# A change to a kernel

A Trainium2 kernel in Tile for eight cores. Each change is traced through the code before it is run; then its result is given, and at the end why.

## The inputs

From the reference program:

~~~python
kernel_name = 'mk_decoder_postln_d1_seqx_r4_0fdf3f'
~~~

The reference program's inputs, by name, type and shape, before any split over the cores:

~~~text
x: bfloat16 [8, 512, 256]
ctx_512: bfloat16 [8, 1024, 128]
L0_attn_W_qkv: bfloat16 [256, 3072]
L0_attn_RF: bfloat16 [16, 64, 64]
L0_attn_W_out: bfloat16 [1024, 256]
L0_attn_b_out: bfloat16 [256]
L0_xattn_Wk: bfloat16 [256, 256]
L0_xattn_bk: bfloat16 [256]
L0_xattn_Wq: bfloat16 [256, 256]
L0_xattn_bq: bfloat16 [256]
L0_xattn_Wv: bfloat16 [256, 256]
L0_xattn_bv: bfloat16 [256]
L0_xattn_Wck: bfloat16 [128, 256]
L0_xattn_bck: bfloat16 [256]
L0_xattn_Wcq: bfloat16 [256, 256]
L0_xattn_bcq: bfloat16 [256]
L0_xattn_Wcv: bfloat16 [128, 256]
L0_xattn_bcv: bfloat16 [256]
L0_xattn_Wp: bfloat16 [256, 256]
L0_xattn_bp: bfloat16 [256]
L0_ffn_gate_w: bfloat16 [8, 256]
L0_ffn_gate_b: bfloat16 [8]
L0_ffn_w1: bfloat16 [8, 1024, 256]
L0_ffn_b1: bfloat16 [8, 1024]
L0_ffn_w2: bfloat16 [8, 256, 1024]
L0_ffn_b2: bfloat16 [8, 256]
~~~

## The kernel

This version passes the check below.

~~~python
from concourse import mybir
import concourse.bass as bass
from concourse.masks import make_identity
BF = mybir.dt.bfloat16
F32 = mybir.dt.float32
U32 = mybir.dt.uint32
I32 = mybir.dt.int32
ET = mybir.EngineType
AF = mybir.ActivationFunctionType
OP = mybir.AluOpType
AX = mybir.AxisListType
PSUM = bass.MemoryType.PSUM
def input_shard_spec():
    C = ("core_a", "core_b", "hbm")
    return {"x": (C, None, None), "ctx_512": (C, None, None)}
def kernel(tc, ins, outs):
    nc = tc.nc
    I = {k.replace("L0_", ""): v for k, v in ins.items()}
    V, S, G, T, SY = nc.vector, nc.scalar, nc.gpsimd, nc.tensor, nc.sync
    CH = [(0, 256), (256, 256)]
    DENSE = 1024
    with (
        tc.tile_pool(name="c", bufs=1) as cp,
        tc.tile_pool(name="w2", bufs=2) as wk,
        tc.tile_pool(name="pp", bufs=8) as ppool,
        tc.tile_pool(name="xp", bufs=3) as xpool,
        tc.tile_pool(name="sh", bufs=1) as shp,
        tc.tile_pool(name="psA", bufs=3, space=PSUM) as psA,
        tc.tile_pool(name="psP", bufs=1, space=PSUM) as psP,
        tc.tile_pool(name="psB", bufs=1, space=PSUM) as psB,
    ):
        def ct(shape, dt=BF, name=None):
            return cp.tile(shape, dt, name=name)
        def big():
            return psA.tile([128, 1024], F32, name="big")
        roomy = [True]
        def ff(dt=F32):
            sh = [128, 512] if dt == F32 else [128, 1024]
            if roomy[0]:
                return psA.tile(sh, dt, name="wide", tag="big")
            return psB.tile(sh, dt, name="one", tag="sm")
        def ffb():
            return ff(BF)
        def sm():
            return psB.tile([128, 512], F32, name="sm")
        def smb():
            return psB.tile([128, 1024], BF, name="smb", tag="sm")
        warm = cp.tile([128, 512], BF, name="warm")
        V.memset(warm[:], 0.0)
        rfbd = cp.tile([128, 8, 128], BF, name="rfbd", tag="rf")
        V.memset(rfbd[:], 0.0)
        W = I["attn_W_qkv"]
        wkT = shp.tile([128, 8, 256], BF, name="wkT", tag="s0")
        wqT = shp.tile([128, 8, 256], BF, name="wqT", tag="s1")
        SY.dma_start_transpose(out=wkT[:], in_=W[:, 1024:2048])
        rf = I["attn_RF"].rearrange("(j t) d r -> t d j r", t=2)
        SY.dma_start(out=rfbd[0:64, :, 0:64], in_=rf[0])
        SY.dma_start(out=rfbd[64:128, :, 64:128], in_=rf[1])
        xT = ct([128, 2, 512], name="xT")
        SY.dma_start_transpose(out=xT[:], in_=I["x"][0])
        xtok = ct([128, 4, 256], name="xtok")
        SY.dma_start(out=xtok[:], in_=I["x"][0].rearrange("(t p) d -> p t d", p=128))
        SY.dma_start_transpose(out=wqT[:], in_=W[:, 0:1024])
        wva = shp.tile([128, 2, 1024], BF, name="wva", tag="s2")
        SY.dma_start(out=wva[:], in_=W.rearrange("(k p) n -> p k n", p=128)[:, :, 2048:3072])
        wout = shp.tile([128, 8, 256], BF, name="wout", tag="s3")
        SY.dma_start(out=wout[:], in_=I["attn_W_out"].rearrange("(j p) n -> p j n", p=128))
        ctxT = ct([128, 1024], name="ctxT")
        SY.dma_start_transpose(out=ctxT[:].rearrange("p (o n) -> p o n", o=1), in_=I["ctx_512"][0])
        def bcast_row(name, n=256):
            t = ct([128, n], name="bc_" + name)
            G.dma_start(out=t[:], in_=I[name][None, :].to_broadcast([128, n]))
            return t
        def wload(name, kk):
            t = ct([128, kk, 256], name="w_" + name)
            SY.dma_start(out=t[:], in_=I[name].rearrange("(k p) n -> p k n", p=128))
            return t
        wck_, wcv_ = wload("xattn_Wck", 1), wload("xattn_Wcv", 1)
        wq_, wcq_, wk_, wv_ = wload("xattn_Wq", 2), wload("xattn_Wcq", 2), wload("xattn_Wk", 2), wload("xattn_Wv", 2)
        wp_ = wload("xattn_Wp", 2)
        bout = bcast_row("attn_b_out")
        brow = cp.tile([1, 3, 16, 32], BF, name="brow", tag="brw")
        V.memset(brow[:], 0.0)
        for (nm, si, o) in (("bck", 2, 16), ("bq", 0, 0), ("bcq", 0, 16), ("bk", 1, 0)):
            G.dma_start(out=brow[0:1, si, :, o:o + 16], in_=I["xattn_" + nm].rearrange("(o h d) -> o h d", o=1, d=16))
        bcvB, bvB, bpB = bcast_row("xattn_bcv"), bcast_row("xattn_bv"), bcast_row("xattn_bp")
        hsel = ct([16, 8, 128], name="hsel")
        G.memset(hsel[:], 1.0)
        G.affine_select(out=hsel[:], in_=hsel[:], compare_op=OP.is_ge, fill=0.0, base=0,
                        pattern=[[128, 8], [1, 128]], channel_multiplier=-64)
        G.affine_select(out=hsel[:], in_=hsel[:], compare_op=OP.is_ge, fill=0.0, base=63,
                        pattern=[[-128, 8], [-1, 128]], channel_multiplier=64)
        ident = ct([128, 128], name="ident")
        make_identity(nc, ident[:])
        causal = ct([128, 2, 128], name="causal")
        V.memset(causal[:], 1.0)
        G.affine_select(out=causal[:], in_=causal[:], compare_op=OP.is_ge, fill=0.0, base=0,
                        pattern=[[0, 2], [1, 128]], channel_multiplier=-1)
        ones = ct([128, 16], name="ones")
        V.memset(ones[:], 1.0)
        cst = ct([128, 4], F32, name="cst")
        V.memset(cst[:, 0:1], -0.5)
        ltri = ct([128, 128], name="ltri")
        V.memset(ltri[:], 1.0)
        G.affine_select(out=ltri[:], in_=ltri[:], compare_op=OP.is_gt, fill=0.0, base=0,
                        pattern=[[1, 128]], channel_multiplier=-1)
        allone = ct([128, 128], name="allone")
        V.memset(allone[:], 1.0)
        iotaw = ct([128, 256], name="iotaw")
        G.iota(iotaw[:], pattern=[[1, 256]], base=0, channel_multiplier=0, allow_small_or_imprecise_dtypes=True)
        iota8 = ct([128, 8], F32, name="iota8")
        G.iota(iota8[:], pattern=[[1, 8]], base=0, channel_multiplier=0, allow_small_or_imprecise_dtypes=True)
        gbB = bcast_row("ffn_gate_b", 8)
        gw = ct([8, 256], name="gw")
        G.dma_start(out=gw[:], in_=I["ffn_gate_w"][:, :])
        b2r = ct([8, 256], name="b2r")
        G.dma_start(out=b2r[:], in_=I["ffn_b2"][:, :])
        w1T, w2T = [None] * 8, [None] * 8
        def expert_loads():
            late = {5: ("s2", "s6"), 6: ("s3", "s4")}
            for e in range(8):
                if e in late:
                    w1T[e] = shp.tile([128, 2, 1024], BF, name="w1T%d" % e, tag=late[e][0])
                    w2T[e] = shp.tile([128, 8, 256], BF, name="w2T%d" % e, tag=late[e][1])
                elif e == 7:
                    wt7 = shp.tile([128, 2, 8, 256], BF, name="wt7", tag="s5")
                    w1T[e] = wt7[:, 0].rearrange("p (k a) b -> p k (a b)", k=2)
                    w2T[e] = wt7[:, 1]
                else:
                    w1T[e] = ct([128, 2, 1024], name="w1T%d" % e)
                    w2T[e] = ct([128, 8, 256], name="w2T%d" % e)
                SY.dma_start_transpose(out=w1T[e][:] if e < 7 else w1T[e], in_=I["ffn_w1"][e])
                SY.dma_start_transpose(out=w2T[e][:] if e < 7 else w2T[e], in_=I["ffn_w2"][e])
        wfk = shp.tile([128, 2, 1024], BF, name="wfk", tag="s4")
        wfq = shp.tile([128, 2, 1024], BF, name="wfq", tag="s6")
        phik = shp.tile([128, 4, 1024], BF, name="phik", tag="s5")
        phiq = shp.tile([128, 8, 512], BF, name="phiq", tag="s7")
        xb = ct([128, 4, 256], F32, name="xb")
        ks = ct([128, 8, 2], name="ks")
        V.memset(ks[:], 0.0)
        kvbd = cp.tile([128, 8, 128], BF, name="kvbd", tag="kvbd")
        V.memset(kvbd[:], 0.0)
        def burn(ps, cols):
            while cols > 0:
                n = min(cols, 512)
                T.matmul(ps[:, 0:n], warm[:, 0:128], warm[:, 0:n], start=True, stop=True)
                cols -= n
        def burn_pv(cols):
            burn(psP.tile([128, 512], F32, name="bn", tag="pv"), cols)
        def phik_tile(t, act):
            ps = big()
            for hf in range(2):
                for kk in range(2):
                    T.matmul(ps[:, hf * 512:hf * 512 + 512], xT[:, kk, t * 128:t * 128 + 128],
                             wfk[:, kk, hf * 512:hf * 512 + 512], start=kk == 0, stop=kk == 1)
            evac(act, phik[:, t], ps[:], True)
        def evac(act, dst, src, relu=False):
            if act:
                S.activation(dst, src, AF.Relu if relu else AF.Copy)
            elif relu:
                V.tensor_scalar(dst, src, 0.0, None, OP.max)
            else:
                V.tensor_copy(dst, src)
        def fuse(dst, wT, kk, act):
            ps = big()
            for j in range(8):
                T.matmul(ps[:, j * 128:j * 128 + 128], wT[:, j, kk * 128:kk * 128 + 128], rfbd[:, j, :], start=True, stop=True)
            evac(act, dst[:, kk], ps[:])
        def phiq_unit(jj, act):
            ps = big()
            for u in range(2):
                for kk in range(2):
                    T.matmul(ps[:, u * 512:u * 512 + 512], wfq[:, kk, (2 * jj + u) * 128:(2 * jj + u) * 128 + 128],
                             xT[:, kk, :], start=kk == 0, stop=kk == 1)
            evac(act, phiq[:, 2 * jj:2 * jj + 2], ps[:].rearrange("p (j n) -> p j n", j=2), True)
        def kct_unit(g, hf, ps, act):
            T.matmul(ps[:], wckp[:].rearrange("p h z -> p (h z)")[:, g * 128:g * 128 + 128],
                     ctxT[:, hf * 512:hf * 512 + 512], start=True, stop=True)
            if act:
                S.activation(KCT[:, g, hf * 512:hf * 512 + 512], ps[:], AF.Identity, bias=bcol[:, 2, g:g + 1])
            else:
                V.tensor_scalar(KCT[:, g, hf * 512:hf * 512 + 512], ps[:], bcol[:, 2, g:g + 1], None, OP.add)
        def vc_unit(k2, ps):
            for u in range(2):
                T.matmul(ps[:, u * 256:u * 256 + 256], ctxT[:, (k2 * 2 + u) * 128:(k2 * 2 + u) * 128 + 128], wcv_[:, 0, :], start=True, stop=True)
            S.copy(VC[:, k2 * 2:k2 * 2 + 2, :, 0:16], ps[:].rearrange("p (u h d) -> p u h d", u=2, d=16))
        def pvb():
            return psP.tile([128, 512], F32, name="pvx", tag="pv")
        def norm_mm():
            ps = ff()
            for t in range(4):
                for j in range(8):
                    T.matmul(ps[:, t * 16 + 2 * j:t * 16 + 2 * j + 2], phiq[:, j, t * 128:t * 128 + 128], ks[:, j, :],
                             start=True, stop=True)
            nrm = ct([128, 64], F32, name="nrm")
            V.tensor_scalar(nrm[:], ps[:, 0:64], 1e-6, None, OP.add)
            recb = ct([128, 64], name="recb")
            with nc.allow_low_precision("normaliser reciprocal rounded to bf16 as a matmul operand"):
                V.reciprocal(recb[:], nrm[:])
            return recb
        def x1_tile(t):
            ps = ff()
            for j in range(8):
                T.matmul(ps[:, 0:256], phiq[:, j, t * 128:t * 128 + 128], gm[0][:, j, :], start=j == 0, stop=j == 7)
            r = wk.tile([128, 256], F32, name="r1")
            V.tensor_tensor(r[:], ps[:, 0:256], xb[:, t], OP.add)
            mu, rs = stats(r[:], "a")
            x1b = wk.tile([128, 256], BF, name="x1b")
            V.tensor_scalar(x1b[:], r[:], mu, rs, OP.subtract, OP.mult)
            x1f = wk.tile([128, 256], F32, name="x1f")
            G.tensor_scalar(x1f[:], r[:], mu, rs, OP.subtract, OP.mult)
            G.tensor_tensor(x1p[:, t], x1f[:], bpB2[:], OP.add)
            return x1b
        def x1_turn(t, x1b, act):
            pt = ffb()
            for kk in range(2):
                T.transpose(pt[:, kk * 128:kk * 128 + 128], x1b[:, kk * 128:kk * 128 + 128], ident[:])
            evac(act, x1T[:, :, t * 128:t * 128 + 128], pt[:, 0:256].rearrange("p (k n) -> p k n", k=2))
        def qk_unit(lo, n, dst, wt, si, gg, alt):
            m = 512 // n
            ps = ff()
            for u in range(m):
                g = gg + u
                for kk in range(2):
                    T.matmul(ps[:, u * n:u * n + n], wt[:, kk].rearrange("p h z -> p (h z)")[:, g * 128:g * 128 + 128],
                             x1T[:, kk, lo:lo + n], start=kk == 0, stop=kk == 1)
            if alt:
                for u in range(m):
                    g = gg + u
                    S.activation(dst[:, g, lo:lo + n], ps[:, u * n:u * n + n], AF.Identity, bias=bcol[:, si, g:g + 1])
            else:
                V.tensor_tensor(dst[:, gg:gg + m, lo:lo + n], ps[:, 0:m * n].rearrange("p (g n) -> p g n", g=m),
                                bcol[:, si, gg:gg + m].unsqueeze(2).to_broadcast([128, m, n]), OP.add)
        def va_unit(lo, n, act):
            nt, t0 = n // 128, lo // 128
            ps = ff()
            for t in range(nt):
                for kk in range(2):
                    T.matmul(ps[:, t * 256:t * 256 + 256], x1T[:, kk, lo + t * 128:lo + t * 128 + 128], wv_[:, kk, :], start=kk == 0, stop=kk == 1)
            evac(act, VA[:, t0:t0 + nt, :, 0:16], ps[:, 0:256 * nt].rearrange("p (t h d) -> p t h d", t=nt, d=16))
        def value_bias():
            bs = ct([128, 256], name="bs")
            G.tensor_tensor(bs[:], bvB[:], bcvB[:], OP.add)
            pt = smb()
            for kk in range(2):
                T.transpose(pt[:, kk * 128:kk * 128 + 128], bs[:, kk * 128:kk * 128 + 128], ident[:])
            bt = ct([128, 2, 128], name="bt")
            V.tensor_copy(bt[:], pt[:, 0:256].rearrange("p (k n) -> p k n", k=2))
            ps = sm()
            for kk in range(2):
                T.matmul(ps[:, 0:256], bt[:, kk], wp_[:, kk, :], start=kk == 0, stop=kk == 1)
            V.tensor_tensor(bpB2[:], ps[:, 0:256], bpB[:], OP.add)
        def start_phase():
            for kk in range(2):
                fuse(wfk, wkT, kk, kk == 0)
            for t in range(4):
                G.tensor_tensor(xb[:, t], xtok[:, t], bout[:], OP.add)
            burn_pv(1024)
            for t in range(4):
                phik_tile(t, t % 2 == 0)
            fuse(wfq, wqT, 0, True)
            fuse(wfq, wqT, 1, False)
            bias_cols()
            kct_unit(0, 0, pvb(), True)
            at = shp.tile([128, 2, 1024], BF, name="at", tag="s0")
            for kk in range(2):
                ps = big()
                for hf in range(2):
                    for t in range(4):
                        T.matmul(ps[:, hf * 512:hf * 512 + 512], xtok[:, t, kk * 128:kk * 128 + 128],
                                 phik[:, t, hf * 512:hf * 512 + 512], start=t == 0, stop=t == 3)
                evac(kk == 0, at[:, kk], ps[:])
                phiq_unit(kk, kk == 1)
            ps = sm()
            for j in range(8):
                for t in range(4):
                    T.matmul(ps[:, j:j + 1], phik[:, t, j * 128:j * 128 + 128], ones[:, 0:1], start=t == 0, stop=t == 3)
            V.tensor_copy(ks[0:64, :, 0], ps[0:64, 0:8])
            V.tensor_copy(ks[64:128, :, 1], ps[64:128, 0:8])
            phiq_unit(2, False)
            for jj in range(2):
                ps = big()
                for u in range(4):
                    j = jj * 4 + u
                    for kk in range(2):
                        T.matmul(ps[:, u * 128:u * 128 + 128], wva[:, kk, j * 128:j * 128 + 128], at[:, kk, j * 128:j * 128 + 128],
                                 start=kk == 0, stop=kk == 1)
                pv3 = ps[:, 0:512].rearrange("p (j r) -> p j r", j=4)
                for q in range(2):
                    evac(jj == 0, kvbd[64 * q:64 * q + 64, jj * 4:jj * 4 + 4, 64 * q:64 * q + 64],
                         pv3[64 * q:64 * q + 64, :, 64 * q:64 * q + 64])
            phiq_unit(3, True)
            kct_unit(0, 1, pvb(), True)
            recb = norm_mm()
            Gm = shp.tile([128, 8, 256], BF, name="Gm", tag="s2")
            gm.append(Gm)
            for jj in range(2):
                ps = big()
                for u in range(4):
                    j = jj * 4 + u
                    T.matmul(ps[:, u * 256:u * 256 + 256], kvbd[:, j, :], wout[:, j, :], start=True, stop=True)
                evac(True, Gm[:, jj * 4:jj * 4 + 4], ps[:].rearrange("p (j n) -> p j n", j=4))
            pt = ffb()
            for t in range(4):
                T.transpose(pt[0:16, t * 128:t * 128 + 128], recb[:, t * 16:t * 16 + 16], ident[:])
            recT = ct([16, 512], name="recT")
            V.tensor_copy(recT[:], pt[0:16, 0:512])
            vc_unit(0, pvb())
            value_bias()
            for jj in range(4):
                ps = big()
                for u in range(2):
                    T.matmul(ps[:, u * 512:u * 512 + 512], hsel[:, 2 * jj + u, :], recT[:], start=True, stop=True)
                V.tensor_tensor(phiq[:, 2 * jj:2 * jj + 2], phiq[:, 2 * jj:2 * jj + 2], ps[:].rearrange("p (j n) -> p j n", j=2), OP.mult)
                if jj < 3:
                    vc_unit(jj + 1, pvb())
            x1s = [x1_tile(0), x1_tile(1)]
            burn_pv(512)
            x1_turn(0, x1s[0], False)
            x1s.append(x1_tile(2))
            x1_turn(1, x1s[1], True)
            x1s.append(x1_tile(3))
            lo, n = CH[0]
            k = 0
            for (dst, wt, si) in ((QT, wqq, 0), (KT, wkp, 1)):
                for gg in (0, 2):
                    qk_unit(lo, n, dst, wt, si, gg, k % 2 == 0)
                    k += 1
            va_unit(lo, n, True)
            x1_turn(2, x1s[2], True)
            x1_turn(3, x1s[3], True)
        gm = []
        bpB2 = ct([128, 256], F32, name="bpB2")
        wqq = ct([128, 2, 16, 32], name="wqq")
        wkp = ct([128, 2, 16, 32], name="wkp")
        wckp = ct([128, 16, 32], name="wckp")
        V.memset(wkp[:], 0.0)
        V.memset(wckp[:], 0.0)
        def hv(t):
            return t[:].rearrange("p k (h d) -> p (k h) d", d=16)
        G.tensor_copy(wckp[:, :, 16:32], hv(wck_))
        G.tensor_copy(wqq[:].rearrange("p k h z -> p (k h) z")[:, :, 0:16], hv(wq_))
        G.tensor_copy(wqq[:].rearrange("p k h z -> p (k h) z")[:, :, 16:32], hv(wcq_))
        G.tensor_copy(wkp[:].rearrange("p k h z -> p (k h) z")[:, :, 0:16], hv(wk_))
        x1p = ct([128, 4, 256], F32, name="x1p")
        x1T = ct([128, 2, 512], name="x1T")
        QT = shp.tile([128, 4, 512], BF, name="QT", tag="s0")
        KT = shp.tile([128, 4, 512], BF, name="KT", tag="s1")
        KCT = shp.tile([128, 4, 1024], BF, name="KCT", tag="kct")
        VC = ct([128, 8, 16, 32], name="VC")
        VA = ct([128, 4, 16, 32], name="VA")
        V.memset(VC[:], 0.0)
        V.memset(VA[:], 0.0)
        V.memset(VC[:, :, :, 16:17], 1.0)
        V.memset(VA[:, :, :, 16:17], 1.0)
        x2 = xb
        acc = xb
        x2h = cp.tile([128, 4, 256], BF, name="x2h", tag="rf")
        hTs = [ct([128, 8, 256], name="hT%d" % i) for i in range(2)]
        for h in hTs:
            G.memset(h[:], 0.0)
        xsT = ct([128, 2, 512], name="xsT")
        G.memset(xsT[:], 0.0)
        ysT = ct([128, 2, 512], name="ysT")
        ybs = [ct([128, 2, 256], name="yb%d" % i) for i in range(2)]
        for h in ybs:
            G.memset(h[:], 0.0)
        osb = cp.tile([128, 4, 256], BF, name="osb", tag="kvbd")
        gwT = ct([128, 2, 8], name="gwT")
        b1T = ct([128, 8, 8], F32, name="b1T")
        bcol = ct([128, 3, 4], F32, name="bcol")
        def bias_cols():
            ps = sm()
            for si in range(3):
                for g in range(4):
                    T.matmul(ps[:, si * 4 + g:si * 4 + g + 1], brow[0:1, si].rearrange("o h z -> o (h z)")[:, g * 128:g * 128 + 128],
                             ones[0:1, 0:1], start=True, stop=True)
            V.tensor_copy(bcol[:], ps[:, 0:12].rearrange("p (s g) -> p s g", s=3))
        def gate_cols():
            b1r = cp.tile([8, 1024], BF, name="b1r", tag="brw")
            G.dma_start(out=b1r[:], in_=I["ffn_b1"][:, :])
            ps = smb()
            for kk in range(2):
                T.transpose(ps[:, kk * 8:kk * 8 + 8], gw[:, kk * 128:kk * 128 + 128], ident[0:8, 0:8])
            for hb in range(8):
                T.transpose(ps[:, 16 + hb * 8:16 + hb * 8 + 8], b1r[:, hb * 128:hb * 128 + 128], ident[0:8, 0:8])
            V.tensor_copy(gwT[:], ps[:, 0:16].rearrange("p (k e) -> p k e", k=2))
            V.tensor_copy(b1T[:], ps[:, 16:80].rearrange("p (k e) -> p k e", k=8))
        def drain(g):
            for _ in g:
                pass
        def stats(r, sx):
            st = wk.tile([128, 6], F32, name="st" + sx)
            V.bn_stats(st[:], r)
            mv = wk.tile([128, 2], F32, name="mv" + sx)
            V.bn_aggr(mv[:], st[:])
            rs = wk.tile([128, 2], F32, name="rs" + sx)
            G.tensor_scalar(rs[:, 0:1], mv[:, 1:2], 1e-5, None, OP.add)
            G.tensor_tensor(rs[:, 1:2], rs[:, 0:1], cst[:, 0:1], OP.pow)
            return mv[:, 0:1], rs[:, 1:2]
        def attn2_chunk(lo, n, Qs, Ks, Qc, Kc, fill, ysb, steps):
            d0, nt = lo // 128, n // 128
            def pack(items):
                us, cur, tot = [], [], 0
                for (kt, q0, w) in items:
                    if tot + w > 512:
                        us.append((cur, tot))
                        cur, tot = [], 0
                    cur.append((kt, q0, w, tot))
                    tot += w
                us.append((cur, tot))
                return us
            cross = [(kt, 0, n) for kt in range(8)]
            self_ = [(kt, 0, n) for kt in range(d0)] + [(d0 + i, i * 128, n - i * 128) for i in range(nt)]
            todo = []
            for g in range(4):
                for u in pack(cross):
                    todo.append((g, 0, u))
                for u in pack(self_):
                    todo.append((g, 1, u))
            pvt = {}
            late = []
            def scores(i):
                g, kind, (items, tot) = todo[i]
                Q, K = (Qs, Ks) if kind else (Qc, Kc)
                scs = [psA.tile([128, 2, 512], F32, name="sc", tag="big") for _ in range(2)]
                for (kt, q0, w, off) in items:
                    for hh in range(4):
                        T.matmul(scs[hh // 2][:, hh % 2, off:off + w], K[32 * hh:32 * hh + 32, g, kt * 128:kt * 128 + 128],
                                 Q[32 * hh:32 * hh + 32, g, lo + q0:lo + q0 + w], start=True, stop=True)
                P = []
                for pr in range(2):
                    p = ppool.tile([128, 2, 512], BF, name="P")
                    S.activation(p[:, :, 0:tot], scs[pr][:, :, 0:tot], AF.Exp, scale=0.25)
                    if kind:
                        for (kt, q0, w, off) in items:
                            if kt >= d0:
                                G.tensor_tensor(p[:, :, off:off + 128], p[:, :, off:off + 128], causal[:], OP.mult)
                    P.append(p)
                return P
            def group_end(g, po):
                pt = smb()
                for qt in range(nt):
                    for s in range(2):
                        c0 = (qt * 2 + s) * 128
                        T.transpose(pt[:, c0:c0 + 128], po[:, s, qt * 128:qt * 128 + 128], ident[:])
                p5 = pt[:, 0:256 * nt].rearrange("p (t s h z) -> p t s h z", t=nt, s=2, h=4)
                rc = wk.tile([128, 2, 2, 4, 1], F32, name="rc")
                V.reciprocal(rc[:, 0:nt], p5[:, :, :, :, 16:17])
                yt = wk.tile([128, 2, 2, 4, 16], F32, name="yt")
                for s in range(2):
                    V.tensor_tensor(yt[:, 0:nt, s], p5[:, :, s, :, 0:16], rc[:, 0:nt, s].to_broadcast([128, nt, 4, 16]), OP.mult)
                V.tensor_tensor(ysb[:, 0:nt, g * 64:g * 64 + 64].rearrange("p t (h d) -> p t h d", h=4),
                                yt[:, 0:nt, 0], yt[:, 0:nt, 1], OP.add)
            def pvs_(i, P):
                g, kind, (items, tot) = todo[i]
                if g not in pvt:
                    pvt[g] = psP.tile([128, 512], F32, name="pv")
                pv = pvt[g]
                vt = VA if kind else VC
                b = 256 * kind
                for (kt, q0, w, off) in items:
                    first, last = (kt == 0), (kt == (d0 + nt - 1 if kind else 7))
                    for hh in range(4):
                        T.matmul(pv[32 * hh:32 * hh + 32, b + q0:b + q0 + w], vt[:, kt, g * 4 + hh, :],
                                 P[hh // 2][:, hh % 2, off:off + w], start=first, stop=last, skip_group_check=True)
                if i + 1 == len(todo) or todo[i + 1][0] != g:
                    po = wk.tile([128, 2, 256], BF, name="pvo")
                    V.tensor_copy(po[:, :, 0:n], pv[:].rearrange("p (s m) -> p s m", s=2)[:, :, 0:n])
                    late.append((g, po))
            Ps = {}
            for i in range(len(todo) + 2):
                if i < len(todo):
                    Ps[i] = scores(i)
                next(fill, 0)
                if late:
                    group_end(*late.pop())
                if i >= 2:
                    pvs_(i - 2, Ps.pop(i - 2))
                if steps > 1:
                    next(fill, 0)
            group_end(*late.pop())
        def post_attn2(lo, n, ysb, route, tail):
            d0, nt = lo // 128, n // 128
            al = ff
            pt = al(BF)
            for qt in range(nt):
                for kk in range(2):
                    c0 = (qt * 2 + kk) * 128
                    T.transpose(pt[:, c0:c0 + 128], ysb[:, qt, kk * 128:kk * 128 + 128], ident[:])
            yT = wk.tile([128, 4, 128], BF, name="yT")
            V.tensor_copy(yT[:, 0:2 * nt], pt[:, 0:256 * nt].rearrange("p (k n) -> p k n", k=2 * nt))
            yield 1
            ps = al(F32)
            for qt in range(nt):
                for kk in range(2):
                    T.matmul(ps[:, qt * 256:qt * 256 + 256], yT[:, qt * 2 + kk], wp_[:, kk, :], start=kk == 0, stop=kk == 1)
            xlos = []
            for qt in range(nt):
                t = d0 + qt
                r = wk.tile([128, 256], F32, name="r2")
                V.tensor_tensor(r[:], ps[:, qt * 256:qt * 256 + 256], x1p[:, t], OP.add)
                mu, rs = stats(r[:], "b")
                V.tensor_scalar(x2[:, t], r[:], mu, rs, OP.subtract, OP.mult)
                if tail:
                    S.copy(x2h[:, t], x2[:, t])
                else:
                    V.tensor_copy(x2h[:, t], x2[:, t])
                xlo = wk.tile([128, 256], BF, name="xlo")
                V.tensor_tensor(xlo[:], x2[:, t], x2h[:, t], OP.subtract)
                xlos.append(xlo)
            yield 1
            yield 1
            yield 1
            pt = al(BF)
            for qt in range(nt):
                for z in range(2):
                    src = xlos[qt][:] if z else x2h[:, d0 + qt]
                    for kk in range(2):
                        c0 = (qt * 4 + z * 2 + kk) * 128
                        T.transpose(pt[:, c0:c0 + 128], src[:, kk * 128:kk * 128 + 128], ident[:])
            xhl = wk.tile([128, 8, 128], BF, name="xhl")
            if tail:
                S.copy(xhl[:, 0:4], pt[:, 0:512].rearrange("p (k n) -> p k n", k=4))
                V.tensor_copy(xhl[:, 4:4 * nt], pt[:, 512:512 * nt].rearrange("p (k n) -> p k n", k=4 * nt - 4))
            else:
                V.tensor_copy(xhl[:, 0:4 * nt], pt[:, 0:512 * nt].rearrange("p (k n) -> p k n", k=4 * nt))
            yield 1
            ps = al(F32)
            for qt in range(nt):
                for z in range(4):
                    T.matmul(ps[:, qt * 8:qt * 8 + 8], xhl[:, qt * 4 + z], gwT[:, z % 2, :], start=z == 0, stop=z == 3)
            lg = wk.tile([128, 2, 8], F32, name="lg")
            V.tensor_tensor(lg[:, 0:nt], ps[:, 0:8 * nt].rearrange("p (t e) -> p t e", t=nt), gbB[:].unsqueeze(1).to_broadcast([128, nt, 8]), OP.add)
            for qt in range(nt):
                m8 = wk.tile([128, 8], F32, name="m8")
                i8 = wk.tile([128, 8], U32, name="i8")
                V.max_with_indices(m8[:], i8[:], lg[:, qt])
                idf = wk.tile([128, 1], F32, name="idf")
                V.tensor_copy(idf[:], i8[:, 0:1])
                V.tensor_scalar(route["ol"][:, qt, 0:8], iota8[:], idf[:], None, OP.is_equal)
                V.tensor_scalar(route["ol"][:, qt, 8:16], iota8[:], idf[:], None, OP.is_gt)
            yield 1
            yield 1
            yield from route_chunk(lo, n, route, al)
            pt = al(BF)
            for qt in range(nt):
                T.transpose(pt[0:8, qt * 128:qt * 128 + 128], route["ol"][:, qt, 0:8], ident[:])
            ohT = wk.tile([8, 256], BF, name="ohT")
            V.tensor_copy(ohT[:, 0:n], pt[0:8, 0:n])
            yield 1
            ps = al(F32)
            for qt in range(nt):
                T.matmul(ps[:, qt * 256:qt * 256 + 256], ohT[:, qt * 128:qt * 128 + 128], b2r[:], start=True, stop=True)
            V.tensor_tensor(acc[:, d0:d0 + nt], ps[:, 0:256 * nt].rearrange("p (t d) -> p t d", t=nt), x2[:, d0:d0 + nt], OP.add)
            yield 1
        def new_route(i):
            return {"i": i, "ol": ct([128, 2, 16], name="ol%d" % i), "perm": ct([128, 2, 256], name="perm%d" % i),
                    "permT": ct([128, 2, 256], name="permT%d" % i)}
        def route_chunk(lo, n, R, al):
            nt = n // 128
            ol = R["ol"]
            ps = al(F32)
            for t in range(nt):
                mm = [(ltri, ol[:, t, 0:8])] + [(allone, ol[:, u, 0:8]) for u in range(t)] + [(allone, ol[:, u, 8:16]) for u in range(nt)]
                for i, (a, b) in enumerate(mm):
                    T.matmul(ps[:, t * 8:t * 8 + 8], a[:], b, start=i == 0, stop=i == len(mm) - 1)
            for t in range(nt):
                T.matmul(ps[0:1, 64:80], ones[:, 0:1], ol[:, t, :], start=t == 0, stop=t == nt - 1)
            ci = ct([1, 16], I32, name="ci%d" % R["i"])
            V.tensor_scalar(ci[:, 0:8], ps[0:1, 64:72], 1.0, None, OP.max)
            V.tensor_copy(ci[:, 8:16], ps[0:1, 72:80])
            pm = wk.tile([128, 2, 8], F32, name="pm")
            V.tensor_tensor(pm[:, 0:nt], ps[:, 0:8 * nt].rearrange("p (t e) -> p t e", t=nt), ol[:, 0:nt, 0:8], OP.mult)
            pg = wk.tile([128, 2], F32, name="pg")
            V.tensor_reduce(pg[:, 0:nt], pm[:, 0:nt], AX.X, OP.add)
            for t in range(nt):
                V.tensor_scalar(R["perm"][:, t, 0:n], iotaw[:, 0:n], pg[:, t:t + 1], None, OP.is_equal)
            yield 1
            yield 1
            b0 = R["i"] * 8
            R["ci"] = ci
            pt = al(BF)
            for t in range(nt):
                for b in range(nt):
                    T.transpose(pt[:, b * 256 + t * 128:b * 256 + t * 128 + 128], R["perm"][:, t, b * 128:b * 128 + 128], ident[:])
            for b in range(nt):
                V.tensor_copy(R["permT"][:, b, 0:n], pt[:, b * 256:b * 256 + n])
            yield 1
        def ffn_counts(n, R, engs):
            b0 = R["i"] * 8
            _, cnt = nc.values_load_multi_w_load_instructions(R["ci"][0:1, 0:8], engines=[e for (_, e) in engs], min_val=1, max_val=n,
                                                              skip_runtime_bounds_check_because="a count of at most n one-hot rows, floored at 1")
            for (eng, et) in engs:
                R[et] = []
                for e in range(8):
                    sr = eng.shape_register(b0 + e)
                    eng.move_shape([sr], [[(1, cnt[e])]])
                    R[et].append(sr)
        def ffn_regs(n, R):
            _, base = nc.values_load_multi_w_load_instructions(R["ci"][0:1, 9:16], engines=[ET.Pool], min_val=0, max_val=n,
                                                               skip_runtime_bounds_check_because="a prefix sum of counts of n one-hot rows")
            R["base"] = [0] + list(base)
            ffn_counts(n, R, [(T, ET.PE), (V, ET.DVE)])
        def ffn_chunk(lo, n, R, tail):
            t0, nt = lo // 128, n // 128
            ps = ff()
            for kk in range(2):
                for t in range(nt):
                    T.matmul(ps[:, kk * 256:kk * 256 + n], x2h[:, t0 + t, kk * 128:kk * 128 + 128], R["perm"][:, t, 0:n],
                             start=t == 0, stop=t == nt - 1)
            V.tensor_copy(xsT[:, :, 0:n], ps[:].rearrange("p (k n) -> p k n", k=2)[:, :, 0:n])
            yield 1
            def hstep(e, half, xs):
                pe, dv = R[ET.PE][e], R[ET.DVE][e]
                hT = hTs[e % 2]
                for hp in range(4 * half, 4 * half + 4, 2):
                    ps = ff()
                    for u in range(2):
                        for kk in range(2):
                            T.matmul(ps[:, u * 256:u * 256 + n].shape_from_register(pe), w1T[e][:, kk, (hp + u) * 128:(hp + u) * 128 + 128],
                                     xs[:, kk, 0:n].shape_from_register(pe), start=kk == 0, stop=kk == 1)
                    for u in range(2):
                        hb = hp + u
                        if roomy[0] and (hp // 2) % 2:
                            ac = R[ET.Activation][e]
                            S.activation(hT[:, hb, 0:n].shape_from_register(ac), ps[:, u * 256:u * 256 + n].shape_from_register(ac),
                                         AF.Relu, bias=b1T[:, hb, e:e + 1])
                        else:
                            V.tensor_scalar(hT[:, hb, 0:n].shape_from_register(dv), ps[:, u * 256:u * 256 + n].shape_from_register(dv),
                                            b1T[:, hb, e:e + 1], 0.0, OP.add, OP.max)
                    yield 1
            def ystep(e):
                pe, dv = R[ET.PE][e], R[ET.DVE][e]
                hT = hTs[e % 2]
                yb = ybs[e % 2]
                ps = ff()
                for kk in range(2):
                    for hb in range(8):
                        T.matmul(ps[:, kk * 256:kk * 256 + n].shape_from_register(pe), w2T[e][:, hb, kk * 128:kk * 128 + 128],
                                 hT[:, hb, 0:n].shape_from_register(pe), start=hb == 0, stop=hb == 7)
                for kk in range(2):
                    if roomy[0] and kk:
                        ac = R[ET.Activation][e]
                        S.activation(yb[:, kk, 0:n].shape_from_register(ac), ps[:, kk * 256:kk * 256 + n].shape_from_register(ac), AF.Copy)
                    else:
                        V.tensor_scalar(yb[:, kk, 0:n].shape_from_register(dv), ps[:, kk * 256:kk * 256 + n].shape_from_register(dv), 1.0, None, OP.mult)
                G.tensor_copy(ysT[:, :, bass.ds(R["base"][e], n)] if e else ysT[:, :, 0:n], yb[:, :, 0:n])
            def take(e):
                xs = xpool.tile([128, 2, 256], BF, name="xs")
                G.tensor_copy(xs[:, :, 0:n], xsT[:, :, bass.ds(R["base"][e], n)] if e else xsT[:, :, 0:n])
                return xs
            xq = [take(0), take(1)]
            for e in range(9):
                if e < 8:
                    xs = xq.pop(0)
                    yield from hstep(e, 0, xs)
                if e:
                    ystep(e - 1)
                    yield 1
                if e < 8:
                    yield from hstep(e, 1, xs)
                    if e + 2 < 8:
                        xq.append(take(e + 2))
            pt = ffb()
            for b in range(nt):
                for kk in range(2):
                    T.transpose(pt[:, b * 256 + kk * 128:b * 256 + kk * 128 + 128], ysT[:, kk, b * 128:b * 128 + 128], ident[:])
            ys = wk.tile([128, 2, 256], BF, name="ys")
            V.tensor_copy(ys[:, 0:nt], pt[:, 0:256 * nt].rearrange("p (b d) -> p b d", b=nt))
            for t in range(nt):
                ps = ff()
                for b in range(nt):
                    T.matmul(ps[:, 0:256], R["permT"][:, b, t * 128:t * 128 + 128], ys[:, b], start=b == 0, stop=b == nt - 1)
                V.tensor_tensor(acc[:, t0 + t], ps[:, 0:256], acc[:, t0 + t], OP.add)
                mu, rs = stats(acc[:, t0 + t], "c")
                V.tensor_scalar(osb[:, t0 + t], acc[:, t0 + t], mu, rs, OP.subtract, OP.mult)
                yield 1
        R = [new_route(0), new_route(1)]
        ysbs = [wk.tile([128, 2, 256], BF, name="ysb") for _ in range(2)]
        with tc.manual_schedule(engines={ET.PE}):
            burn(big(), 512 * 14)
            start_phase()
            expert_loads()
            gate_cols()
            lo, n = CH[1]
            def qk_step(*a):
                def f():
                    qk_unit(*a)
                    yield 1024
                return f
            def va_step():
                va_unit(lo, n, False)
                yield 512
            qk = [qk_step(lo, n, dst, wt, si, gg, False) for (dst, wt, si) in ((QT, wqq, 0), (KT, wkp, 1)) for gg in (0, 2)] + [va_step]
            def fill1():
                for g in range(1, 4):
                    kct_unit(g, 0, ff(), False)
                    yield 1024
                    kct_unit(g, 1, ff(), False)
                    yield 1024
                    for _ in range(g - 1):
                        yield from qk.pop(0)()
                for f in qk:
                    yield from f()
            f1 = fill1()
            roomy[0] = False
            attn2_chunk(*CH[0], QT, KT, QT, KCT, f1, ysbs[0], 1)
            drain(f1)
            def fill2():
                yield from post_attn2(*CH[0], ysbs[0], R[0], False)
                ffn_regs(CH[0][1], R[0])
                yield 1
                yield from ffn_chunk(*CH[0], R[0], False)
            f2 = fill2()
            attn2_chunk(*CH[1], QT, KT, QT, KCT, f2, ysbs[1], 1)
            roomy[0] = True
            ffn_counts(CH[0][1], R[0], [(S, ET.Activation)])
            for _ in post_attn2(*CH[1], ysbs[1], R[1], True):
                for _ in range(3):
                    next(f2, 0)
            ffn_regs(CH[1][1], R[1])
            ffn_counts(CH[1][1], R[1], [(S, ET.Activation)])
            drain(f2)
        ev0 = shp.tile([128, 8, 512], BF, name="ev0", tag="s7")
        ev1 = shp.tile([128, 8, 512], BF, name="ev1", tag="kct")
        with tc.collective(replica_groups=[list(range(8))], shared_outs=[ev0[:], ev1[:]], sems=2) as cc:
            (ra, rb) = cc.sems
            cc.remote_dma_broadcast_einops(ev0[:], osb[:, 0:2].rearrange("p t d -> p (t d)"), remote_sem=ra, repeat="R p f -> S p R f")
            drain(ffn_chunk(*CH[1], R[1], True))
            cc.remote_dma_broadcast_einops(ev1[:], osb[:, 2:4].rearrange("p t d -> p (t d)"), remote_sem=rb, repeat="R p f -> S p R f")
            cc.wait_inc(ra, 16, acquire=[ev0[:]])
            cc.wait_inc(rb, 16, acquire=[ev1[:]])
        for c, ev in enumerate((ev0, ev1)):
            for b in range(8):
                (SY if b % 2 else S).dma_start(out=outs[0][b, 256 * c:256 * c + 256].rearrange("(t p) d -> p t d", p=128),
                                               in_=ev[:, b].rearrange("p (t d) -> p t d", t=2))
~~~

## The check

Each version is built for the chip and then run in the instruction-level simulator with its race detector on. The run must end, and the outputs must be finite and agree with the reference within bounds. A version can fail by a data race, a semaphore race, a deadlock, NaN or inf, wrong values, a read of memory that it has not written, or a refusal by the build. The simulator fills memory that was never written with NaN and refuses most reads of bytes that still belong to an earlier tile. Tile gives a tile its slot at its first write; tiles of one tag take their slots in the order in which the code first writes them, while other ready work may be reordered; a deadlock over slots is found when the kernel is built.

## Change 1, to the kernel above

~~~diff
--- before.py
+++ after.py
@@ -18,6 +18,7 @@
     I = {k.replace("L0_", ""): v for k, v in ins.items()}
     V, S, G, T, SY = nc.vector, nc.scalar, nc.gpsimd, nc.tensor, nc.sync
     CH = [(0, 256), (256, 256)]
+    LIM = 57600.0
     DENSE = 1024
     with (
         tc.tile_pool(name="c", bufs=1) as cp,
@@ -33,6 +34,8 @@
             return cp.tile(shape, dt, name=name)
         def big():
             return psA.tile([128, 1024], F32, name="big")
+        def big_b():
+            return psA.tile([128, 1024], BF, name="bigb", tag="big")
         roomy = [True]
         def ff(dt=F32):
             sh = [128, 512] if dt == F32 else [128, 1024]
@@ -488,7 +491,7 @@
                 for kk in range(2):
                     c0 = (qt * 2 + kk) * 128
                     T.transpose(pt[:, c0:c0 + 128], ysb[:, qt, kk * 128:kk * 128 + 128], ident[:])
-            yT = wk.tile([128, 4, 128], BF, name="yT")
+            yT = wk.tile([128, 4, 128], BF, name="yT", bufs=1)
             V.tensor_copy(yT[:, 0:2 * nt], pt[:, 0:256 * nt].rearrange("p (k n) -> p k n", k=2 * nt))
             yield 1
             ps = al(F32)
@@ -519,7 +522,7 @@
                     for kk in range(2):
                         c0 = (qt * 4 + z * 2 + kk) * 128
                         T.transpose(pt[:, c0:c0 + 128], src[:, kk * 128:kk * 128 + 128], ident[:])
-            xhl = wk.tile([128, 8, 128], BF, name="xhl")
+            xhl = wk.tile([128, 8, 128], BF, name="xhl", bufs=1)
             if tail:
                 S.copy(xhl[:, 0:4], pt[:, 0:512].rearrange("p (k n) -> p k n", k=4))
                 V.tensor_copy(xhl[:, 4:4 * nt], pt[:, 512:512 * nt].rearrange("p (k n) -> p k n", k=4 * nt - 4))
@@ -555,7 +558,7 @@
             V.tensor_tensor(acc[:, d0:d0 + nt], ps[:, 0:256 * nt].rearrange("p (t d) -> p t d", t=nt), x2[:, d0:d0 + nt], OP.add)
             yield 1
         def new_route(i):
-            return {"i": i, "ol": ct([128, 2, 16], name="ol%d" % i), "perm": ct([128, 2, 256], name="perm%d" % i),
+            return {"i": i, "ci": ct([1, 16], I32, name="ci%d" % i), "ol": ct([128, 2, 16], name="ol%d" % i), "perm": ct([128, 2, 256], name="perm%d" % i),
                     "permT": ct([128, 2, 256], name="permT%d" % i)}
         def route_chunk(lo, n, R, al):
             nt = n // 128
@@ -567,7 +570,7 @@
                     T.matmul(ps[:, t * 8:t * 8 + 8], a[:], b, start=i == 0, stop=i == len(mm) - 1)
             for t in range(nt):
                 T.matmul(ps[0:1, 64:80], ones[:, 0:1], ol[:, t, :], start=t == 0, stop=t == nt - 1)
-            ci = ct([1, 16], I32, name="ci%d" % R["i"])
+            ci = R["ci"]
             V.tensor_scalar(ci[:, 0:8], ps[0:1, 64:72], 1.0, None, OP.max)
             V.tensor_copy(ci[:, 8:16], ps[0:1, 72:80])
             pm = wk.tile([128, 2, 8], F32, name="pm")
@@ -579,7 +582,6 @@
             yield 1
             yield 1
             b0 = R["i"] * 8
-            R["ci"] = ci
             pt = al(BF)
             for t in range(nt):
                 for b in range(nt):
@@ -677,6 +679,87 @@
                 V.tensor_scalar(osb[:, t0 + t], acc[:, t0 + t], mu, rs, OP.subtract, OP.mult)
                 yield 1
         R = [new_route(0), new_route(1)]
+        bones = ct([128, 32], name="bones")
+        G.memset(bones[:], 1.0)
+        G.affine_select(out=bones[:], in_=bones[:], compare_op=OP.is_ge, fill=0.0, base=0,
+                        pattern=[[-16, 32]], channel_multiplier=1)
+        G.affine_select(out=bones[:], in_=bones[:], compare_op=OP.is_ge, fill=0.0, base=15,
+                        pattern=[[16, 32]], channel_multiplier=-1)
+        flag = ct([1, 1], I32, name="flag")
+        def bound_steps():
+            mx = ct([128, 4], F32, name="mx")
+            for i, (src, c0) in enumerate(((QT, 0), (KT, 0), (KCT, 0), (KCT, 512))):
+                sq = shp.tile([128, 4, 512], BF, name="sq", tag="s7")
+                V.tensor_tensor(sq[:], src[:, :, c0:c0 + 512], src[:, :, c0:c0 + 512], OP.mult)
+                yield 1
+                yield 1
+                ps = ff()
+                for g in range(4):
+                    T.matmul(ps[32 * g:32 * g + 32, :], bones[:], sq[:, g], start=True, stop=True)
+                V.tensor_reduce(mx[:, i:i + 1], ps[:], AX.X, OP.max)
+                yield 1
+            k2 = ct([128, 2], F32, name="k2")
+            V.tensor_reduce(k2[:, 0:1], mx[:, 1:4], AX.X, OP.max)
+            V.tensor_tensor(k2[:, 1:2], k2[:, 0:1], mx[:, 0:1], OP.mult)
+            okb = ct([128, 1], name="okb")
+            V.tensor_scalar(okb[:], k2[:, 1:2], LIM, None, OP.is_le)
+            yield 1
+            ps = ff()
+            T.matmul(ps[0:1, 0:1], okb[:], allone[:, 0:1], start=True, stop=True)
+            V.tensor_scalar(flag[:], ps[0:1, 0:1], -1.0, 128.0, OP.mult, OP.add)
+            yield 1
+        def true_max():
+            neg = ct([128, 128], F32, name="neg")
+            G.memset(neg[:], 0.0)
+            G.affine_select(out=neg[:], in_=neg[:], compare_op=OP.is_ge, fill=-3.0e38, base=0,
+                            pattern=[[-1, 128]], channel_multiplier=1)
+            mcol = ct([128, 4, 32], F32, name="mcol")
+            for t in range(4):
+                for h in range(16):
+                    g, p0 = h // 4, (h % 4) * 32
+                    q = QT[p0:p0 + 32, g, t * 128:t * 128 + 128]
+                    ps = big()
+                    for hf in range(2):
+                        T.matmul(ps[:, hf * 512:hf * 512 + 512], q, KCT[p0:p0 + 32, g, hf * 512:hf * 512 + 512], start=True, stop=True)
+                    V.tensor_reduce(mcol[:, t, 16 + h:17 + h], ps[:], AX.X, OP.max)
+                    ps = big()
+                    T.matmul(ps[:, 0:t * 128 + 128], q, KT[p0:p0 + 32, g, 0:t * 128 + 128], start=True, stop=True)
+                    V.tensor_tensor(ps[:, t * 128:t * 128 + 128], ps[:, t * 128:t * 128 + 128], neg[:], OP.add)
+                    V.tensor_reduce(mcol[:, t, h:h + 1], ps[:, 0:t * 128 + 128], AX.X, OP.max)
+            mneg = ct([128, 4, 32], name="mneg")
+            V.tensor_scalar(mneg[:], mcol[:], -1.0, None, OP.mult)
+            pt = big_b()
+            for t in range(4):
+                T.transpose(pt[0:32, t * 128:t * 128 + 128], mneg[:, t], ident[:])
+            mT = ct([32, 512], name="mT")
+            V.tensor_copy(mT[:], pt[0:32, 0:512])
+            sel = cp.tile([32, 2, 4, 4, 32], BF, name="sel", tag="brw")
+            G.memset(sel[:], 0.0)
+            rows = ct([1, 4, 4, 32], name="rows")
+            G.memset(rows[:], 0.0)
+            G.memset(rows[:, 0, :, 0:16], 1.0)
+            G.memset(rows[:, 1, :, 16:32], 1.0)
+            G.memset(rows[:, 2, :, 16:17], 1.0)
+            G.memset(rows[:, 3, :, 0:1], 1.0)
+            for kind in range(2):
+                z = 0 if kind else 16
+                v = sel[:, kind, :, :, z:z + 1]
+                G.affine_select(out=v, in_=v, compare_op=OP.not_equal, fill=1.0, base=-16 * kind,
+                                pattern=[[-4, 4], [-1, 4], [0, 1]], channel_multiplier=1)
+            ps = big()
+            for i in range(4):
+                T.matmul(ps[:, i:i + 1], rows[:, i].rearrange("o h z -> o (h z)"), ones[0:1, 0:1], start=True, stop=True)
+            cols = ct([128, 4], F32, name="cols")
+            V.tensor_copy(cols[:], ps[:, 0:4])
+            QC = shp.tile([128, 4, 512], BF, name="QC", tag="s7")
+            for kind, dst in ((1, QC), (0, QT)):
+                for g in range(4):
+                    ps = big()
+                    T.matmul(ps[:, 0:512], sel[:, kind, g].rearrange("c h z -> c (h z)"), mT[:], start=True, stop=True)
+                    V.scalar_tensor_tensor(dst[:, g], QT[:, g], cols[:, kind:kind + 1], ps[:, 0:512], OP.mult, OP.add)
+            V.tensor_scalar(KT[:], KT[:], cols[:, 2:3], None, OP.add)
+            V.tensor_scalar(KCT[:], KCT[:], cols[:, 3:4], None, OP.add)
+            return QC
         ysbs = [wk.tile([128, 2, 256], BF, name="ysb") for _ in range(2)]
         with tc.manual_schedule(engines={ET.PE}):
             burn(big(), 512 * 14)
@@ -708,14 +791,26 @@
             attn2_chunk(*CH[0], QT, KT, QT, KCT, f1, ysbs[0], 1)
             drain(f1)
             def fill2():
+                yield from bound_steps()
                 yield from post_attn2(*CH[0], ysbs[0], R[0], False)
-                ffn_regs(CH[0][1], R[0])
-                yield 1
-                yield from ffn_chunk(*CH[0], R[0], False)
             f2 = fill2()
             attn2_chunk(*CH[1], QT, KT, QT, KCT, f2, ysbs[1], 1)
+            drain(f2)
+            unsafe = nc.values_load(flag[0:1, 0:1], min_val=0, max_val=128,
+                                    skip_runtime_bounds_check_because="128 minus a count of at most 128 ones")
+            with tc.If(unsafe != 0, preferred_fallthrough_block=False):
+                roomy[0] = True
+                QC = true_max()
+                roomy[0] = False
+                none = iter(())
+                for c in range(2):
+                    attn2_chunk(*CH[c], QT, KT, QC, KCT, none, ysbs[c], 1)
+                roomy[0] = True
+                drain(post_attn2(*CH[0], ysbs[0], R[0], True))
             roomy[0] = True
+            ffn_regs(CH[0][1], R[0])
             ffn_counts(CH[0][1], R[0], [(S, ET.Activation)])
+            f2 = ffn_chunk(*CH[0], R[0], False)
             for _ in post_attn2(*CH[1], ysbs[1], R[1], True):
                 for _ in range(3):
                     next(f2, 0)
~~~

### Trace

1. The diff, hunk by hunk.
- `LIM = 57600.0`; new helper `big_b`, a bf16 [128,1024] tile in tag "big" of psA.
- `yT` and `xhl` get `bufs=1` in place of the pool's 2.
- `ci` moves from `route_chunk` to `new_route`; `R["ci"] = ci` goes.
- New tiles `bones`, `flag`; generator `bound_steps` (`sq` in tag s7, `mx`, `k2`, `okb`).
- New `true_max`: `neg`, `mcol`, `mneg`, `mT`, `sel` (tag brw), `rows`, `cols`, `QC` (tag s7), and in-place edits of QT, KT, KCT.
- `fill2` becomes bound steps plus `post_attn2`; it is drained, a flag is loaded, and a `tc.If` recomputes attention. `ffn_regs` and the first `ffn_chunk` move after it.

2. Space. Tag sums per partition, padded to 32 bytes. Pool c before: weights of experts 0 to 4 are 40960; VC 8192, VA 4096, hT 8192, x1p 4096, xb 4096; the rest added tile by tile brings the pool to 118656. Pool sh: s0, s1, s2, s3, s4, s6 at 4096 and s5, s7, kct at 8192 give 49152. Pool pp 16384, xp 3072. Pool w2 is 12384 twice, 24768. Total 212032 against about 208 KiB.
Change: minus 1024 (`yT`) minus 2048 (`xhl`). Plus `bones` 64, `flag` 32, `mx` 32, `k2` 32, `okb` 32, `neg` 512, `mcol` 512, `mneg` 256, `mT` 1024, `rows` 1024, `cols` 32, which is 3552. New total 212512, about 300 bytes under. `sel` is 2048 bytes in brw, whose largest tile is `brow` at 3072; `sq` and `QC` are 4096 in an 8192 slot. PSUM keeps 3×2+1+1 = 8 banks. The Trainium skill's SBUF page gives about 208 KiB usable, so it fits, narrowly.

3. Single-buffered `yT` and `xhl`. Could a second writer meet an unread first? Each is written once per `post_attn2` and read by the matmuls after the next yield. The calls for CH[0], the branch's CH[0] and CH[1] never overlap: `drain(f2)` comes before the branch, and `ffn_chunk` touches neither. The slot is free by then.

4. Slot s7. Writers in order: phiq, four `sq`, `QC`, ev0. phiq's last reads are `x1_tile(3)` in `start_phase`, before chunk 0. For i=0, `V.tensor_tensor(sq[:], src..., src...)` fills it, four matmuls read it two yields later; i=1 waits only for those matmuls, which precede its own in PE order. i=3 likewise. `QC` waits for i=3; ev0 for `QC`. No waiter sits in front of its releaser on PE.

5. Are QT, KT, KCT complete when squared? `fill1` writes KCT groups 1 to 3 and QT/KT columns 256 to 511, and `drain(f1)` precedes chunk 1. KCT[:,0] comes from the two `kct_unit(0, ...)` calls. `c0` 0 and 512 cover KCT's 1024 columns.

6. The bound matmul. `bones[p,m]` is 1 for 16m ≤ p ≤ 16m+15, so m 0 to 7 select half-heads and m 8 to 31 are zero columns. Output `ps[32 * g:32 * g + 32, :]` is 32 partitions by 512 fp32, one bank. Does `start=True` for g=1 damage g=0? The Trainium skill's PSUM page confines the clear to the quadrants written, and nothing accumulates. All 128 partitions are written before `V.tensor_reduce(mx[:, i:i + 1], ps[:], ...)`. The single "sm" slot is consumed before each yield, so `group_end` can take it next.

7. The flag. Each passing row gives okb 1; the ones matmul gives 128 and `-1.0*128 + 128.0` gives 0. If one row fails, flag is 1. All four `mx` columns are written before `mx[:, 1:4]` is read. A passing bound means |q·k| ≤ about 240, times 0.25 is 60, and exp(60) is finite. `flag` is int32 in SBUF, written before `values_load`.

8. Branch, if taken: scores. `q = QT[p0:p0 + 32, ...]` meets KCT or KT at the same p0; both halves of the 32 rows are in play, but KT's z 16–31 and KCT's z 0–15 are zero through `wkp`/`wckp` memsets and zero `brow` parts. For t=0 the self product is 128 wide, for t=3 512, one bank. `neg` keeps 0 where p ≥ j, which is causal with queries on partitions. Its add has one PSUM input and an fp32 PSUM output, both legal. Every `mcol` column 0–15 and 16–31 is written for every t.

9. Branch: shift. `sel` sets row 4g+h at z=16 for kind 0 and 16+4g+h at z=0 for kind 1. `mT` is written on all 32 rows. QC is made first from unmodified QT with `cols[:,1]` keeping z 16–31, adding −max at z=0; then QT keeps z 0–15 with −max at z=16. KT gains 1 at z=16, KCT 1 at z=0. Those rows were zero, so the product is score minus maximum. `attn2_chunk(*CH[c], QT, KT, QC, KCT, ...)` passes them in signature order Qs, Ks, Qc, Kc. `sel`'s slot follows `b1r`, already transposed in `gate_cols`.

10. Branch rerun. `post_attn2(*CH[0], ...)` overwrites x2, x2h, ol, perm, permT and acc. acc aliases x2, yet `x2[:, t]` is recomputed from `x1p`, which nothing in the branch changes, so a second run does not add twice. `ci` is now one tile per route, so a load after the branch reads the latest copy. If the branch is skipped, nothing outside reads `mcol`, `QC` or the others.

11. The moved FFN. `ffn_regs` and both `ffn_counts` for R[0] now precede `ffn_chunk`, with `roomy[0] = True`, so `R[ET.Activation]` exists before any `ac` use. xsT is written before `take`. `post_attn2` for CH[1] has 12 yields, so f2 advances 36 of its 43 (1+4+35+1+2).
Formerly chunk 1's 26 calls spent 13 on post and registers and 13 on the FFN, and f2 was finished by then. Does the leftover matter? R[1]'s shape registers start at 8, R[0]'s stop at 7; each route keeps its own `base` list. The remaining work of experts 6 and 7 uses R[0] only, and `drain(f2)` comes before CH[1]'s FFN overwrites xsT, hTs or ysT. More Pool values are live at once; the register limit is not printed.

12. PSUM interleave in that phase. Each step of `post_attn2` and `ffn_chunk` reads its `ff()` tile before yielding, so three "big" slots rotate with no held tile. The two generators share no single-buffered tile of `w2` across a yield; of `x2h` and `xb` they use different slices.

13. `tc.If` inside `manual_schedule`. All fills are drained and the tiles used in the branch have pre-branch releasers that do not lie in it. The branch has no DMA and no collective, so cores may choose differently without holding a peer. How the builder treats an If there is not printed.

14. Weighing. No fault found. The riskiest new access is the reuse of s7 by `sq`, `QC` and then ev0, closed by Tile's waits for the slot's earlier uses, none of which stands behind its waiter in PE order. The remaining doubts are the margin of about 300 bytes and the branch's build. The forecast is that it passes.

Verdict before the run: it passes the check (chance of passing: 80 in 100).

### Result

The version passed the check.

## Why change 1 passed

A near version read memory that it had not written, or went out of bounds:

~~~text
concourse.bass_interp.WorkerFailure: Worker process crashed during simulation: 1 (exit code 1), 2 (exit code 1), 3 (exit code 1), 4 (exit code 1), 5 (exit code 1), 6 (exit code 1), 7 (exit code 1), 8 (exit code 1)
Worker 1 raised RuntimeError: Attempt to read data for sbuf tensor ci0_3848 (id: 406) accessed memory that's potentially conflicting with
- ci0_1956 (line 34, id: 256)
~~~

From that version to this one:

~~~diff
--- before.py
+++ after.py
@@ -559,5 +559,5 @@
             yield 1
         def new_route(i):
-            return {"i": i, "ol": ct([128, 2, 16], name="ol%d" % i), "perm": ct([128, 2, 256], name="perm%d" % i),
+            return {"i": i, "ci": ct([1, 16], I32, name="ci%d" % i), "ol": ct([128, 2, 16], name="ol%d" % i), "perm": ct([128, 2, 256], name="perm%d" % i),
                     "permT": ct([128, 2, 256], name="permT%d" % i)}
         def route_chunk(lo, n, R, al):
@@ -571,5 +571,5 @@
             for t in range(nt):
                 T.matmul(ps[0:1, 64:80], ones[:, 0:1], ol[:, t, :], start=t == 0, stop=t == nt - 1)
-            ci = ct([1, 16], I32, name="ci%d" % R["i"])
+            ci = R["ci"]
             V.tensor_scalar(ci[:, 0:8], ps[0:1, 64:72], 1.0, None, OP.max)
             V.tensor_copy(ci[:, 8:16], ps[0:1, 72:80])
@@ -583,5 +583,4 @@
             yield 1
             b0 = R["i"] * 8
-            R["ci"] = ci
             pt = al(BF)
             for t in range(nt):
~~~

The place most exposed is the count row after the new `tc.If`. The 26 `next(fill, 0)` calls of `attn2_chunk` for `CH[1]` run `post_attn2` for `CH[0]` before it: `bound_steps` yields 14 times and `post_attn2` 12, so `drain(f2)` only ends the generator. The arm runs `post_attn2` for `CH[0]` again. Then `ffn_regs(CH[0][1], R[0])` and `ffn_counts` load `R["ci"]` on every path.

Here `new_route` makes one `ci` tile per route and `route_chunk` uses `ci = R["ci"]`. Both runs write the same tile, so the load finds bytes written under its own name whether the arm executes or not.

In the near version `route_chunk` called `ct([1, 16], I32, name="ci%d" % R["i"])` on each run, in pool c with `bufs=1`, and set `R["ci"] = ci`. Building the arm calls it a second time and leaves Python's `R["ci"]` on that second tile, whose only writes lie inside the arm. The message says so: reading `ci0_3848` meets memory conflicting with `ci0_1956`, the first tile in the same slot. Likely the flag was 0 and the arm was skipped; the message does not print the branch taken.

The deciding rule comes from the check's text and the message: most reads of bytes still belonging to an earlier tile are refused, this load's among them. The other objects used after the join, such as `perm`, `permT`, `ol`, `x2h` and `acc`, are likewise allocated once.

On a chip. No chip run of this version is shown, and a pass in the simulator leaves that open.

The trace in hindsight. The forecast was right. Step 10 decided it: "`ci` is now one tile per route". It did not say that a second tile written only in the arm would be unowned when the arm is skipped, and step 14 ranked the s7 reuse above this.

The recount agrees: 212032 − 3072 + 3552 = 212512 bytes, about 300 under; `post_attn2` yields 12 times, `ffn_chunk` 43.

Steps 11 and 13 left the Pool register limit and the builder's handling of the If open; the pass settles that this program builds. Whether the arm's shifted attention gives right values is not shown by this result if the arm was skipped.

To carry over. When a generator that allocates tiles is run again inside a conditional arm, check each handle read after the join: it must name a tile written on the path that skips the arm too, not one that only the arm writes.
